# A change to a kernel

A Trainium2 kernel in Tile for eight cores. Each change is traced through the code before it is run; then its result is given, and at the end why.

## The inputs

From the reference program:

~~~python
kernel_name = 'mk_flamingo_gated_d2_seqx_r4_9e6c19'
~~~

The reference program's inputs, by name, type and shape, before any split over the cores:

~~~text
x: bfloat16 [4, 512, 256]
ctx_2048: bfloat16 [4, 512, 512]
g_xattn: bfloat16 [2]
g_ffn: bfloat16 [2]
L0_xattn_w_qkv: bfloat16 [768, 256]
L0_xattn_w_proj: bfloat16 [256, 256]
L0_xattn_b_proj: bfloat16 [256]
L0_ffn_Win: bfloat16 [256, 64]
L0_ffn_bin_: bfloat16 [64]
L0_ffn_W1: bfloat16 [64, 16]
L0_ffn_b1: bfloat16 [64, 16]
L0_ffn_W2: bfloat16 [64, 16]
L0_ffn_b2: bfloat16 [64]
L0_ffn_Wout: bfloat16 [64, 256]
L0_ffn_bout: bfloat16 [256]
L1_xattn_Wq: bfloat16 [256, 1024]
L1_xattn_Wkv: bfloat16 [512, 2048]
L1_xattn_null_kv: bfloat16 [2, 64]
L1_xattn_Wout: bfloat16 [1024, 256]
L1_xattn_ln_scale: bfloat16 [256]
L1_xattn_ln_bias: bfloat16 [256]
L1_ffn_Wg: bfloat16 [256, 8]
L1_ffn_bg: bfloat16 [8]
L1_ffn_W1: bfloat16 [8, 256, 1024]
L1_ffn_W2: bfloat16 [8, 1024, 256]
L1_ffn_W3: bfloat16 [8, 256, 1024]
~~~

## The kernel

This version passes the check below.

~~~python
from contextlib import ExitStack
import concourse.bass as bass
import concourse.tile as tile
from concourse import mybir, masks
from concourse.dve_ops import TENSOR_MUL_SAT
BF = mybir.dt.bfloat16
F32 = mybir.dt.float32
FH = mybir.dt.float16
I32 = mybir.dt.int32
U32 = mybir.dt.uint32
ACT = mybir.ActivationFunctionType
ALU = mybir.AluOpType
AX = mybir.AxisListType
ET = mybir.EngineType
PAIR = ("core_a", "core_b")
Z_LO, Z_HI = 1e-20, 1e30
BFMAX = 3.3895313892515355e38
GROUPS = [(0, 7), (7, 14), (14, 16)]
FORCE = False
SAFE = False
def input_shard_spec():
    return {"x": (PAIR, None, None), "ctx_2048": (PAIR, None, None)}
def forward(tc, ins, mine, outer, psO, psM, safe):
    nc = tc.nc
    DT = BF if safe else FH
    es = ExitStack()
    cst = es.enter_context(tc.sbuf_pool(name="cst", bufs=1))
    wk = es.enter_context(tc.sbuf_pool(name="wk", bufs=1))
    sm = es.enter_context(tc.sbuf_pool(name="sm", bufs=4))
    att_cm = tc.sbuf_pool(name="att", bufs=1)
    at = att_cm.__enter__()
    early_cm = tc.sbuf_pool(name="early", bufs=1, side="right")
    ea = early_cm.__enter__()
    psS_cm = tc.psum_pool(name="psS", bufs=2)
    psS = psS_cm.__enter__()
    mm = nc.tensor.matmul
    pe, ac, dv, gp = nc.tensor, nc.scalar, nc.vector, nc.gpsimd
    region = ExitStack()
    region.enter_context(tc.manual_schedule(engines={ET.PE, ET.Activation, ET.Pool}))
    zw = cst.tile([128, 512], BF, name="zw")
    dv.memset(zw[:], 0.0)
    split = [False]
    flip = [0]
    def mtag(bulk=False):
        if split[0]:
            return "m1" if bulk else "m0"
        flip[0] ^= 1
        return f"m{flip[0]}"
    def warm(k):
        if safe:
            return
        pt = psM.tile([128, 512], F32, name="pwarm", tag=mtag())
        for _ in range(k):
            mm(pt[:], zw[:, 0:128], zw[:], start=True, stop=True, skip_group_check=True)
    pid = nc.sync.partition_id()
    half = pid % 2
    xv = ins["x"][0].rearrange("(n t p) d -> n p t d", n=2, p=128)
    xin = cst.tile([128, 4, 256], BF, name="xin")
    ctx = ea.tile([128, 4, 512], BF, name="ctx")
    wqkv = ea.tile([128, 6, 256], BF, name="wqkv")
    wpr = ea.tile([128, 2, 256], BF, name="wpr")
    gg = cst.tile([128, 4], BF, name="gg")
    wsrc = ins["L0_xattn_w_qkv"].rearrange("(t p) d -> p t d", p=128)
    csrc = ins["ctx_2048"][0].rearrange("(t p) d -> p t d", p=128)
    nc.sync.dma_start(out=xin[:, 0:2, :], in_=xv[bass.ds(half, 1)].rearrange("o p t d -> p (o t) d"))
    nc.sync.dma_start(out=xin[:, 2:4, :], in_=xv[bass.ds(1 - half, 1)].rearrange("o p t d -> p (o t) d"))
    ac.dma_start(out=wqkv[:, 0:2, :], in_=wsrc[:, 0:2, :])
    ac.dma_start(out=ctx[:, :, 0:256], in_=csrc[:, :, 0:256])
    nc.sync.dma_start(out=ctx[:, :, 256:512], in_=csrc[:, :, 256:512])
    nc.sync.dma_start(out=wqkv[:, 2:6, :], in_=wsrc[:, 2:6, :])
    zc1 = cst.tile([128, 1], F32, name="zc1")
    dv.memset(zc1[:], 0.0)
    junk = cst.tile([128, 1], F32, name="junk")
    ac.activation(junk[:], zc1[:], ACT.Exp)
    wkv = ea.tile([128, 4, 2048], BF, name="wkv")
    for c0 in (0, 1024, 512, 1536):
        nc.sync.dma_start(out=wkv[:, :, c0:c0 + 512], in_=ins["L1_xattn_Wkv"].rearrange("(c p) f -> p c f", p=128)[:, :, c0:c0 + 512])
    nc.sync.dma_start(out=gg[:, 0:2], in_=ins["g_xattn"].partition_broadcast(128))
    nc.sync.dma_start(out=gg[:, 2:4], in_=ins["g_ffn"].partition_broadcast(128))
    nc.sync.dma_start(out=wpr[:], in_=ins["L0_xattn_w_proj"].rearrange("(t p) d -> p t d", p=128))
    def load(pool, name, shape, src, p0=None):
        t = pool.tile(shape, BF, name=name)
        nc.sync.dma_start(out=t[:], in_=src)
        return t
    win = load(cst, "win", [128, 2, 64], ins["L0_ffn_Win"].rearrange("(k p) m -> p k m", p=128))
    w1b = load(cst, "w1b", [64, 1024], ins["L0_ffn_W1"].rearrange("m h -> (m h)").partition_broadcast(64))
    w1k = cst.tile([65, 1024], BF, name="w1k")
    nc.sync.dma_start(out=w1k[64:65, :], in_=ins["L0_ffn_b1"].rearrange("m h -> (m h)").unsqueeze(0))
    w2c = load(cst, "w2c", [128, 8], ins["L0_ffn_W2"].rearrange("m h -> (m h)").rearrange("(j p) -> p j", p=128))
    binc = load(cst, "binc", [64, 1], ins["L0_ffn_bin_"].unsqueeze(1))
    b2c = load(cst, "b2c", [64, 1], ins["L0_ffn_b2"].unsqueeze(1))
    wo0 = load(cst, "wo0", [64, 256], ins["L0_ffn_Wout"][:, :])
    bo0 = load(cst, "bo0", [128, 256], ins["L0_ffn_bout"].partition_broadcast(128))
    bpr = load(cst, "bpr", [128, 256], ins["L0_xattn_b_proj"].partition_broadcast(128))
    wq1 = load(cst, "wq1", [128, 2, 1024], ins["L1_xattn_Wq"].rearrange("(k p) f -> p k f", p=128))
    nkr = load(ea, "nkr", [128, 64], ins["L1_xattn_null_kv"][0].partition_broadcast(128))
    nvb = load(cst, "nvb", [16, 64], ins["L1_xattn_null_kv"][1].partition_broadcast(16))
    lns = load(ea, "lns", [128, 256], ins["L1_xattn_ln_scale"].partition_broadcast(128))
    lnb = load(ea, "lnb", [128, 256], ins["L1_xattn_ln_bias"].partition_broadcast(128))
    wg = load(cst, "wg", [128, 2, 8], ins["L1_ffn_Wg"].rearrange("(k p) e -> p k e", p=128))
    bgb = load(cst, "bgb", [128, 8], ins["L1_ffn_bg"].partition_broadcast(128))
    wo1 = load(cst, "wo1", [128, 8, 256], ins["L1_xattn_Wout"].rearrange("(k p) d -> p k d", p=128))
    W1, W3, W2 = [], [], []
    for e in range(8):
        W1.append(load(cst, f"mw1_{e}", [128, 2, 1024], ins["L1_ffn_W1"][e].rearrange("(k p) h -> p k h", p=128)))
        if e < 4:
            W3.append(load(cst, f"mw3_{e}", [128, 2, 1024], ins["L1_ffn_W3"][e].rearrange("(k p) h -> p k h", p=128)))
    vaug = at.tile([128, 8, 16, 17], BF, name="vaug")
    ident = cst.tile([128, 128], BF, name="ident")
    masks.make_identity(nc, ident[:])
    identh = cst.tile([128, 128], FH, name="identh")
    dv.tensor_copy(identh[:], ident[:])
    nhalf = cst.tile([128, 4], F32, name="nhalf")
    dv.memset(nhalf[:], -0.5)
    ones = cst.tile([128, 128], BF, name="ones")
    dv.memset(ones[:], 1.0)
    zrow = cst.tile([1, 512], BF, name="zrow")
    dv.memset(zrow[:], 0.0)
    mask8 = cst.tile([128, 8], FH, name="mask8")
    mskt = cst.tile([128, 8], FH, name="mskt")
    gp.memset(mskt[:], 1.0)
    gp.affine_select(mskt[:], mskt[:], [[-16, 8]], ALU.is_ge, 0.0, base=0, channel_multiplier=1)
    gp.affine_select(mask8[:], mskt[:], [[16, 8]], ALU.is_ge, 0.0, base=15, channel_multiplier=-1)
    gp.memset(vaug[:, :, :, 16:17], 1.0)
    tg = cst.tile([128, 4], F32, name="tg")
    zall = cst.tile([128, 64], F32, name="zall")
    iof = cst.tile([128, 256], BF, name="iof")
    io8 = cst.tile([128, 8], F32, name="io8")
    ios = cst.tile([128, 2], F32, name="ios")
    onesh = cst.tile([128, 128], FH, name="onesh")
    ltrih = cst.tile([128, 128], FH, name="ltrih")
    rk0 = cst.tile([128, 256], BF, name="rk0")
    rk1 = cst.tile([128, 128], BF, name="rk1")
    def late_consts():
        gp.iota(iof[:], [[1, 256]], base=0, channel_multiplier=0, allow_small_or_imprecise_dtypes=True)
        gp.iota(io8[:], [[1, 8]], base=0, channel_multiplier=0, allow_small_or_imprecise_dtypes=True)
        gp.iota(ios[:], [[256, 2]], base=1, channel_multiplier=2, allow_small_or_imprecise_dtypes=True)
        gp.tensor_copy(onesh[:], ones[:])
        yield
        gp.affine_select(ltrih[:], onesh[:], [[1, 128]], ALU.is_gt, 0.0, base=0, channel_multiplier=-1)
        gp.tensor_tensor(rk1[:], ltrih[:], ltrih[:], ALU.add)
        gp.tensor_tensor(rk1[:], rk1[:], ident[:], ALU.add)
        yield
        gp.tensor_copy(rk0[:, 0:128], rk1[:])
        gp.tensor_scalar(rk0[:, 128:256], ones[:], 2.0, None, ALU.mult)
        yield
    def stats(src, eps):
        st = sm.tile([128, 6], F32, name="st")
        mv = sm.tile([128, 2], F32, name="mv")
        rs = sm.tile([128, 1], F32, name="rs")
        dv.bn_stats(st[:], src)
        dv.bn_aggr(mv[:], st[:])
        ve = sm.tile([128, 1], F32, name="ve")
        dv.tensor_scalar(ve[:], mv[:, 1:2], eps, None, ALU.add)
        gp.tensor_tensor(rs[:], ve[:], nhalf[:, 0:1], ALU.pow)
        return mv, rs
    def normalize(src, out, mvrs):
        mv, rs = mvrs
        dv.tensor_scalar(out, src, mv[:, 0:1], rs[:], ALU.subtract, ALU.mult)
    def transpose_to(dst_fn, srcs):
        dt = srcs[0].dtype
        pt = psM.tile([128, 8, 128], dt, name="pt", tag=mtag())
        for i, s in enumerate(srcs):
            pe.transpose(pt[:, i, :], s, (identh if dt == FH else ident)[:])
        dst_fn(pt[:, 0:len(srcs), :])
    wqT = ea.tile([128, 2, 512], BF, name="wqT")
    xn0 = ea.tile([128, 4, 256], FH, name="xn0")
    xnT = ea.tile([128, 2, 512], FH, name="xnT")
    ctxT = at.tile([128, 4, 512], BF, name="ctxT")
    qz = at.tile([128, 2, 4, 4, 128], DT, name="qz")
    kT = at.tile([128, 2, 512], DT, name="kT")
    wqT0 = ea.tile([128, 2, 256], BF, name="wqT0")
    q0 = [at.tile([128, 2, 128], DT, name=f"q0_{q}") for q in range(2)]
    def trans_wq():
        transpose_to(lambda p: ac.copy(wqT0[:], p.rearrange("p (k t) c -> p k (t c)", k=2)),
                     [wqkv[:, t, 128 * k:128 * k + 128] for k in range(2) for t in range(2)])
    def trans_wkv():
        transpose_to(lambda p: dv.tensor_copy(wqT[:], p.rearrange("p (k t) c -> p k (t c)", k=2)),
                     [wqkv[:, 2 + t, 128 * k:128 * k + 128] for k in range(2) for t in range(4)])
    def trans_ctx(c, eng):
        transpose_to(lambda p: eng(ctxT[:, c:c + 2, :], p.rearrange("p (c t) k -> p c (t k)", c=2)),
                     [ctx[:, t, 128 * (c + i):128 * (c + i) + 128] for i in range(2) for t in range(4)])
    def trans_x(tp):
        transpose_to(lambda p: dv.tensor_copy(xnT[:, :, 256 * tp:256 * tp + 256], p.rearrange("p (k t) q -> p k (t q)", k=2)),
                     [xn0[:, 2 * tp + t, 128 * k:128 * k + 128] for k in range(2) for t in range(2)])
    def q_proj(qt):
        pq = psM.tile([128, 2, 128], F32, name="pq", tag=mtag())
        for ft in range(2):
            for k in range(2):
                mm(pq[:, ft, :], wqT0[:, k, 128 * ft:128 * ft + 128], xnT[:, k, 128 * qt:128 * qt + 128], start=(k == 0), stop=(k == 1))
        dv.tensor_copy(q0[qt][:], pq[:])
    def q_mask(qt, f):
        g = f % 2
        return dv.tensor_tensor(qz[:, qt, f, :, :], q0[qt][:, f // 2, :].unsqueeze(1).to_broadcast([128, 4, 128]),
                                mask8[:, 4 * g:4 * g + 4].unsqueeze(2).to_broadcast([128, 4, 128]), ALU.mult)
    warm(9)
    trans_wq()
    trans_ctx(0, ac.copy)
    warm(4)
    sts = [stats(xin[:, t, :], 1e-5) for t in range(2)]
    for t in range(2):
        normalize(xin[:, t, :], xn0[:, t, :], sts[t])
    gp.tensor_copy(vaug[:, 0:4, :, 0:16], ctx[:, :, 256:512].rearrange("p t (h d) -> p t h d", d=16))
    trans_x(0)
    warm(1)
    q_proj(0)
    first = [q_mask(0, f) for f in range(4)][-1]
    warm(1)
    wpT = cst.tile([128, 2, 256], BF, name="wpT")
    xb0 = cst.tile([128, 2, 256], BF, name="xb0")
    gsc = cst.tile([128, 256], F32, name="gsc")
    gbi = cst.tile([128, 256], F32, name="gbi")
    def prep_x():
        trans_wkv()
        with tc.issue_after(first.ins):
            sts = [stats(xin[:, t, :], 1e-5) for t in range(2, 4)]
            for t in range(2, 4):
                normalize(xin[:, t, :], xn0[:, t, :], sts[t - 2])
        yield
        trans_x(1)
        yield
        for ft in range(2):
            pk = psM.tile([128, 512], F32, name="pk", tag=mtag())
            for k in range(2):
                mm(pk[:], wqT[:, k, 128 * ft:128 * ft + 128], xnT[:, k, :], start=(k == 0), stop=(k == 1))
            dv.tensor_copy(kT[:, ft, :], pk[:])
            yield
        for tp in range(2):
            pv = psM.tile([128, 2, 256], F32, name="pv", tag=mtag())
            for t in range(2):
                for k in range(2):
                    mm(pv[:, t, :], xnT[:, k, 256 * tp + 128 * t:256 * tp + 128 * t + 128], wqT[:, k, 256:512], start=(k == 0), stop=(k == 1))
            dv.tensor_copy(vaug[:, 4 + 2 * tp:6 + 2 * tp, :, 0:16], pv[:].rearrange("p t (h d) -> p t h d", d=16))
            yield
    w2s = cst.tile([128, 8, 64], BF, name="w2s")
    bo = cst.tile([128, 256], F32, name="bo")
    sTf = cst.tile([65, 128], DT, name="sTf")
    dv.memset(sTf[64:65, :], 1.0)
    def prep_w():
        q_proj(1)
        yield
        for f in range(4):
            q_mask(1, f)
        transpose_to(lambda p: dv.tensor_copy(wpT[:], p.rearrange("p (k t) c -> p k (t c)", k=2)),
                     [wpr[:, t, 128 * k:128 * k + 128] for k in range(2) for t in range(2)])
        yield
        gp.affine_select(w1k[0:64, :], w1b[:], [[1, 64], [0, 16]], ALU.is_equal, 0.0, base=0, channel_multiplier=-1)
        yield
        for t in range(2):
            dv.scalar_tensor_tensor(xb0[:, t, :], bpr[:], tg[:, 0:1], xin[:, t, :], ALU.mult, ALU.add)
        w2t = ea.tile([128, 8, 64], BF, name="w2t")
        gp.affine_select(w2t[:], w2c[:].unsqueeze(2).to_broadcast([128, 8, 64]), [[128, 8], [-16, 64]], ALU.is_ge, 0.0, base=0, channel_multiplier=1)
        gp.affine_select(w2s[:], w2t[:], [[-128, 8], [16, 64]], ALU.is_ge, 0.0, base=15, channel_multiplier=-1)
        yield
        dv.tensor_scalar(bo[:], bo0[:], tg[:, 2:3], None, ALU.mult)
        gp.tensor_scalar(gsc[:], lns[:], tg[:, 1:2], None, ALU.mult)
        gp.tensor_scalar(gbi[:], lnb[:], tg[:, 1:2], None, ALU.mult)
        yield
    k1T = at.tile([128, 8, 512], DT, name="k1T")
    v1 = at.tile([128, 4, 16, 65], DT, name="v1")
    wqn = cst.tile([128, 2, 16], DT, name="wqn")
    pns = {}
    nvx = cst.tile([16, 16, 65], BF, name="nvx")
    def kv1():
        gp.memset(v1[:, :, :, 64:65], 1.0)
        for b in range(2):
            for t in range(4 * b, 4 * b + 4):
                pk = psM.tile([128, 512], F32, name="pk", tag=mtag(True))
                for c in range(4):
                    mm(pk[:], wkv[:, c, 128 * t:128 * t + 128], ctxT[:, c, :], start=(c == 0), stop=(c == 3))
                dv.tensor_copy(k1T[:, t, :], pk[:])
                yield
            for kt in range(4):
                pk = psM.tile([128, 512], F32, name="pk", tag=mtag(True))
                for c in range(4):
                    if b == 1 and c == 2:
                        yield
                    mm(pk[:], ctxT[:, c, 128 * kt:128 * kt + 128], wkv[:, c, 1024 + 512 * b:1024 + 512 * b + 512], start=(c == 0), stop=(c == 3))
                dv.tensor_copy(v1[:, kt, 8 * b:8 * b + 8, 0:64], pk[:].rearrange("p (h d) -> p h d", d=64))
                yield
    def nullprep():
        wqt = ea.tile([128, 2, 16, 64], DT, name="wqt")
        gp.tensor_tensor(wqt[:, 0], wq1[:, 0, :].rearrange("p (h d) -> p h d", d=64), nkr[:].unsqueeze(1).to_broadcast([128, 16, 64]), ALU.mult)
        yield
        gp.tensor_tensor(wqt[:, 1], wq1[:, 1, :].rearrange("p (h d) -> p h d", d=64), nkr[:].unsqueeze(1).to_broadcast([128, 16, 64]), ALU.mult)
        yield
        for k in range(2):
            for g in range(4):
                with nc.allow_low_precision("fp16 weights"):
                    dv.tensor_reduce(wqn[:, k, 4 * g:4 * g + 4], wqt[:, k, 4 * g:4 * g + 4], AX.X, ALU.add)
                yield
        nvt = ea.tile([16, 16, 65], BF, name="nvt")
        gp.memset(nvt[:], 1.0)
        yield
        for h in range(16):
            gp.tensor_copy(nvt[:, h, 0:64], nvb[:])
        gp.affine_select(nvx[:], nvt[:], [[1, 16], [0, 65]], ALU.is_equal, 0.0, base=0, channel_multiplier=-1)
        yield
    if safe:
        idf = cst.tile([128, 128], F32, name="idf")
        dv.tensor_copy(idf[:], ident[:])
        selc = cst.tile([128, 4, 32], F32, name="selc")
        dv.memset(selc[:], 0.0)
        for g in range(4):
            dv.tensor_copy(selc[:, g, 0:32], idf[:, 32 * g:32 * g + 32])
        selh = cst.tile([128, 16], F32, name="selh")
        dv.tensor_tensor(selh[:], selc[:, 0, 0:16], selc[:, 1, 0:16], ALU.add)
        dv.tensor_tensor(selh[:], selh[:], selc[:, 2, 0:16], ALU.add)
        dv.tensor_tensor(selh[:], selh[:], selc[:, 3, 0:16], ALU.add)
        def neg_max_rows(mx, name):
            mp = cst.tile([128, 4, 32], F32, name="mp")
            dv.memset(mp[:], 0.0)
            for g in range(4):
                dv.tensor_scalar(mp[:, g, 0:16], mx, -1.0, None, ALU.mult)
            pm = psM.tile([128, 512], F32, name="pm", tag=mtag())
            mm(pm[:, 0:128], mp[:].rearrange("p a b -> p (a b)"), idf[:], start=True, stop=True)
            mT = cst.tile([128, 128], F32, name=name)
            dv.tensor_copy(mT[:], pm[:, 0:128])
            return mT
        def max0(qt):
            mx = cst.tile([128, 16], F32, name="mx0")
            for h in range(16):
                ft = h // 8
                S = psS.tile([128, 2, 512], F32, name="Sm", tag="s")
                q = qz[:, qt, h // 4, h % 4, :]
                mm(S[:, 0, :], q, ctxT[:, ft, :], start=True, stop=True)
                mm(S[:, 1, :], q, kT[:, ft, :], start=True, stop=True)
                dv.tensor_reduce(mx[:, h:h + 1], S[:].rearrange("p a b -> p (a b)"), AX.X, ALU.max)
            return neg_max_rows(mx[:], f"m0_{qt}")
        def max1(qt, q1):
            nl = cst.tile([128, 16], F32, name="nl")
            pn = psM.tile([128, 512], F32, name="pnm", tag=mtag())
            mm(pn[:, 0:16], pns[qt][:], idf[0:16, 0:16], start=True, stop=True)
            dv.tensor_copy(nl[:], pn[:, 0:16])
            mx = cst.tile([128, 16], F32, name="mx1")
            for t in range(8):
                for o in range(2):
                    S = psS.tile([128, 2, 512], F32, name="Sm", tag="s")
                    mm(S[:, 0, :], q1[:, t, o, :], k1T[:, t, :], start=True, stop=True)
                    dv.tensor_reduce(mx[:, 2 * t + o:2 * t + o + 1], S[:, 0, :], AX.X, ALU.max)
            dv.tensor_tensor(mx[:], mx[:], nl[:], ALU.max)
            return neg_max_rows(mx[:], f"m1_{qt}")
        M0, M1 = {}, {}
    OnL0 = {}
    OnL1 = {}
    q1s = {}
    def keys0(kt, ft):
        return ctxT[:, ft, 128 * kt:128 * kt + 128] if kt < 4 else kT[:, ft, 128 * (kt - 4):128 * (kt - 4) + 128]
    class Tile0:
        def __init__(s, qt, kp, f):
            s.qt, s.kp, s.f = qt, kp, f
        def scores(s):
            ft = s.f // 2
            s.S = psS.tile([128, 2, 512], F32, name="S", tag="s")
            for kk in range(2):
                mm(s.S[:, kk, :], keys0(2 * s.kp + kk, ft), qz[:, s.qt, s.f, :, :], start=True, stop=not safe, skip_group_check=safe)
                if safe:
                    for j in range(4):
                        h = 4 * s.f + j
                        mm(s.S[:, kk, 128 * j:128 * j + 128], selh[0:32, h:h + 1].to_broadcast([32, 128]), M0[s.qt][0:32, :],
                           start=False, stop=(j == 3), skip_group_check=True)
        def exp(s):
            s.P = at.tile([128, 2, 4, 128], BF, name="P", tag="P", bufs=3)
            ac.activation(s.P[:].rearrange("p a b c -> p (a b c)"), s.S[:].rearrange("p a b -> p (a b)"), ACT.Exp, scale=0.25)
        def av(s):
            qt, kp, f = s.qt, s.kp, s.f
            if kp == 0 and f == 0:
                O0[qt] = psO.tile([128, 16, 17], F32, name="O0", tag="o")
                mm(O0[qt][:].rearrange("p a b -> p (a b)"), zrow[:, 0:128], zrow[:, 0:272], start=True, stop=False, skip_group_check=True)
            O = O0[qt]
            for kk in range(2):
                for j in range(4):
                    mm(O[:, 4 * f + j, :], s.P[:, kk, j, :], vaug[:, 2 * kp + kk, 4 * f + j, :],
                       start=False, stop=(kp == 3 and f == 3 and kk == 1), skip_group_check=True)
            if kp == 3 and f == 3:
                zs = zall[:, 32 + 16 * qt:48 + 16 * qt]
                dv.tensor_copy(zs, O[:, :, 16])
                zc = sm.tile([128, 16], F32, name="zc")
                dv.reciprocal(zc[:], zs)
                OnL0[qt] = wk.tile([128, 16, 16], FH, name="On", bufs=2)
                dv.tensor_tensor(OnL0[qt][:], O[:, :, 0:16], zc[:].unsqueeze(2).to_broadcast([128, 16, 16]), ALU.mult)
    O0 = {}
    O1 = {}
    class Tile1:
        def __init__(s, qt, t):
            s.qt, s.t = qt, t
        def scores(s):
            q1 = q1s[s.qt]
            s.S = psS.tile([128, 4, 2, 128], F32, name="S1", tag="s")
            for kt in range(4):
                mm(s.S[:, kt, :, :], k1T[:, s.t, 128 * kt:128 * kt + 128], q1[:, s.t, :, :], start=True, stop=not safe, skip_group_check=safe)
                if safe:
                    for o in range(2):
                        h = 2 * s.t + o
                        mm(s.S[:, kt, o, :], selh[0:32, h:h + 1].to_broadcast([32, 128]), M1[s.qt][0:32, :],
                           start=False, stop=(o == 1), skip_group_check=True)
        def exp(s):
            if s.t == 0:
                pn = pns[s.qt]
                if safe:
                    pm = psM.tile([128, 512], F32, name="pnx", tag=mtag())
                    mm(pm[0:16, 0:128], idf[0:16, 0:16], pn[:], start=True, stop=False, skip_group_check=True)
                    mm(pm[0:16, 0:128], idf[0:16, 0:16], M1[s.qt][0:16, :], start=False, stop=True, skip_group_check=True)
                    pn = pm[0:16, 0:128]
                pnT[s.qt] = wk.tile([16, 128], BF, name="pnT")
                ac.activation(pnT[s.qt][:], pn if safe else pn[:], ACT.Exp, scale=0.125)
            s.P = at.tile([128, 4, 2, 128], BF, name="P1", tag="P", bufs=3)
            ac.activation(s.P[:].rearrange("p a b c -> p (a b c)"), s.S[:].rearrange("p a b c -> p (a b c)"), ACT.Exp, scale=0.125)
        def av(s):
            qt = s.qt
            s.open = (None, 0)
            if s.t == 0:
                OnL1[qt] = wk.tile([128, 16, 64], DT, name="On1")
            for o in range(2):
                h = 2 * s.t + o
                gi = [i for i, (a, b) in enumerate(GROUPS) if a <= h < b][0]
                a, b = GROUPS[gi]
                if h == a:
                    Ot = psO.tile([128, 512], F32, name="O1", tag="o")
                    O1[gi] = Ot
                    mm(Ot[:, 0:65 * (b - a)], pnT[qt][:], nvx[:, a:b, :], start=True, stop=False, skip_group_check=True)
                Ov = O1[gi][:, 0:65 * (b - a)].rearrange("p (h c) -> p h c", c=65)
                for kt in range(4):
                    mm(Ov[:, h - a, :], s.P[:, kt, o, :], v1[:, kt, h, :], start=False, stop=(h == b - 1 and kt == 3), skip_group_check=True)
                s.open = (gi, 65 * (b - a)) if h < b - 1 else (None, 0)
                if h == b - 1:
                    zs = zall[:, 16 * qt + a:16 * qt + b]
                    dv.tensor_copy(zs, Ov[:, :, 64])
                    zr = sm.tile([128, 7], F32, name="zr1")
                    dv.reciprocal(zr[:, 0:b - a], zs)
                    dv.tensor_tensor(OnL1[qt][:, a:b, :], Ov[:, :, 0:64], zr[:, 0:b - a].unsqueeze(2).to_broadcast([128, b - a, 64]), ALU.mult)
                    if gi < 2:
                        later(1, lambda gi=gi: out_transposes(qt, gi))
    pnT = {}
    OTs = {}
    BATCH = [(0, 3), (3, 7), (7, 8)]
    def out_transposes(qt, gi):
        if gi == 0:
            OTs[qt] = wk.tile([128, 8, 128], DT, name="OT")
        a, b = BATCH[gi]
        Onf = OnL1[qt][:].rearrange("p h d -> p (h d)")
        transpose_to(lambda p: dv.tensor_copy(OTs[qt][:, a:b, :], p), [Onf[:, 128 * k:128 * k + 128] for k in range(a, b)])
    x2bs = {}
    q1z = [at.tile([128, 8, 2, 128], DT, name=f"q1z{q}") for q in range(2)]
    for q in range(2):
        for o in range(2):
            gp.memset(q1z[q][64 - 64 * o:128 - 64 * o, :, o, :], 0.0)
    def mid(qt):
        O0T = wk.tile([128, 2, 128], FH, name="O0T")
        Of = OnL0[qt][:].rearrange("p h d -> p (h d)")
        transpose_to(lambda p: dv.tensor_copy(O0T[:], p), [Of[:, 0:128], Of[:, 128:256]])
        yield
        pp = psM.tile([128, 512], F32, name="pp", tag=mtag())
        for f in range(2):
            mm(pp[:, 0:256], O0T[:, f, :], wpT[:, f, :], start=(f == 0), stop=(f == 1))
        x1 = wk.tile([128, 256], F32, name="x1")
        dv.scalar_tensor_tensor(x1[:], pp[:, 0:256], tg[:, 0:1], xb0[:, qt, :], ALU.mult, ALU.add)
        sts = stats(x1[:], 1e-5)
        x1b = wk.tile([128, 256], F32, name="x1b")
        gp.tensor_tensor(x1b[:], x1[:], bo[:], ALU.add)
        xn = wk.tile([128, 256], FH, name="xn")
        normalize(x1[:], xn[:], sts)
        yield
        yield
        if qt == 1:
            yield
        xT = wk.tile([128, 2, 128], FH, name="xT")
        transpose_to(lambda p: dv.tensor_copy(xT[:], p), [xn[:, 0:128], xn[:, 128:256]])
        yield
        ps = psM.tile([128, 512], F32, name="ps", tag=mtag())
        for k in range(2):
            mm(ps[0:64, 0:128], win[:, k, :], xT[:, k, :], start=(k == 0), stop=(k == 1))
        dv.tensor_scalar(sTf[0:64, :], ps[0:64, 0:128], binc[:], None, ALU.add)
        yield
        hT = wk.tile([128, 8, 128], DT, name="hT")
        for jg in range(2):
            ph = psM.tile([128, 4, 128], F32, name="ph", tag=mtag())
            for j in range(4):
                mm(ph[:, j, :], w1k[:, 128 * (4 * jg + j):128 * (4 * jg + j) + 128], sTf[:], start=True, stop=True)
            dv.tensor_scalar(hT[:, 4 * jg:4 * jg + 4, :], ph[:], 0.0, None, ALU.max)
            yield
        pg = psM.tile([128, 512], F32, name="pgf", tag=mtag())
        for j in range(8):
            mm(pg[0:64, 0:128], w2s[:, j, :], hT[:, j, :], start=(j == 0), stop=(j == 7))
        gT = wk.tile([64, 128], DT, name="gT")
        dv.tensor_scalar(gT[:], pg[0:64, 0:128], b2c[:], None, ALU.add)
        yield
        po = psM.tile([128, 512], F32, name="po", tag=mtag())
        mm(po[:, 0:256], gT[:], wo0[:], start=True, stop=True)
        x2 = wk.tile([128, 256], F32, name="x2")
        dv.scalar_tensor_tensor(x2[:], po[:, 0:256], tg[:, 2:3], x1b[:], ALU.mult, ALU.add)
        sts = stats(x2[:], 1e-5)
        x2bs[qt] = wk.tile([128, 256], F32, name="x2b", bufs=2)
        gp.tensor_tensor(x2bs[qt][:], x2[:], gbi[:], ALU.add)
        xn2 = wk.tile([128, 256], FH, name="xn2")
        normalize(x2[:], xn2[:], sts)
        yield
        yield
        if qt == 1:
            yield
        xT2 = wk.tile([128, 2, 128], FH, name="xT2")
        transpose_to(lambda p: dv.tensor_copy(xT2[:], p), [xn2[:, 0:128], xn2[:, 128:256]])
        yield
        q1 = q1z[qt]
        for t4 in range(2):
            pq = psM.tile([128, 4, 128], F32, name="pq1", tag=mtag())
            for t in range(4):
                for k in range(2):
                    mm(pq[:, t, :], wq1[:, k, 128 * (4 * t4 + t):128 * (4 * t4 + t) + 128], xT2[:, k, :], start=(k == 0), stop=(k == 1))
            for o in range(2):
                r = slice(64 * o, 64 * o + 64)
                (ac.copy if o else dv.tensor_copy)(q1[r, 4 * t4:4 * t4 + 4, o, :], pq[r])
            if t4 == 0:
                yield
        pn = psM.tile([128, 512], F32, name="pn", tag=mtag())
        for k in range(2):
            mm(pn[0:16, 0:128], wqn[:, k, :], xT2[:, k, :], start=(k == 0), stop=(k == 1))
        pns[qt] = wk.tile([16, 128], F32, name="pns", bufs=2)
        dv.tensor_copy(pns[qt][:], pn[0:16, 0:128])
        q1s[qt] = q1
        if safe:
            M1[qt] = max1(qt, q1)
        yield
    T = {}
    def tail(qt):
        pp = psM.tile([128, 512], F32, name="pp1", tag=mtag())
        for k in range(7):
            mm(pp[:, 0:256], OTs[qt][:, k, :], wo1[:, k, :], start=(k == 0), stop=False)
        out_transposes(qt, 2)
        mm(pp[:, 0:256], OTs[qt][:, 7, :], wo1[:, 7, :], start=False, stop=True)
        mv, rs = stats(pp[:, 0:256], 1e-6)
        a1 = wk.tile([128, 256], F32, name="a1")
        dv.scalar_tensor_tensor(a1[:], pp[:, 0:256], mv[:, 0:1], gsc[:], ALU.subtract, ALU.mult)
        x3 = wk.tile([128, 256], F32, name="x3")
        dv.scalar_tensor_tensor(x3[:], a1[:], rs[:], x2bs[qt][:], ALU.mult, ALU.add)
        yield
        X = wk.tile([128, 256], FH, name="X", bufs=2)
        normalize(x3[:], X[:], stats(x3[:], 1e-5))
        yield
        XT = wk.tile([128, 2, 128], FH, name="XT")
        transpose_to(lambda p: dv.tensor_copy(XT[:], p), [X[:, 0:128], X[:, 128:256]])
        x3b = wk.tile([128, 256], F32, name="x3b", bufs=2)
        yield
        pl = psM.tile([128, 512], F32, name="pl", tag=mtag())
        for k in range(2):
            mm(pl[:, 0:8], XT[:, k, :], wg[:, k, :], start=(k == 0), stop=(k == 1))
        lg = sm.tile([128, 8], F32, name="lg")
        dv.tensor_tensor(lg[:], pl[:, 0:8], bgb[:], ALU.add)
        mx = sm.tile([128, 8], F32, name="mx")
        ix = sm.tile([128, 8], U32, name="ix")
        dv.max_with_indices(mx[:], ix[:], lg[:])
        ixf = sm.tile([128, 2], F32, name="ixf")
        dv.tensor_copy(ixf[:], ix[:, 0:2])
        oh1 = sm.tile([128, 8], F32, name="oh1")
        dv.tensor_scalar(oh1[:], io8[:], ixf[:, 0:1], None, ALU.is_equal)
        oh2 = sm.tile([128, 8], F32, name="oh2")
        dv.tensor_scalar(oh2[:], io8[:], ixf[:, 1:2], None, ALU.is_equal)
        M = sm.tile([128, 8], BF, name="M")
        dv.tensor_tensor(M[:], oh1[:], oh2[:], ALU.add)
        dm = sm.tile([128, 1], F32, name="dm")
        dv.tensor_tensor(dm[:], mx[:, 0:1], mx[:, 1:2], ALU.subtract)
        th = sm.tile([128, 1], F32, name="th")
        ac.activation(th[:], dm[:], ACT.Tanh, scale=0.5)
        yield
        w1 = sm.tile([128, 1], F32, name="w1")
        dv.tensor_scalar(w1[:], th[:], 0.5, 0.5, ALU.mult, ALU.add)
        w2 = sm.tile([128, 1], F32, name="w2")
        dv.tensor_scalar(w2[:], th[:], -0.5, 0.5, ALU.mult, ALU.add)
        w8 = sm.tile([128, 8], F32, name="w8")
        dv.tensor_scalar(w8[:], oh1[:], w1[:], None, ALU.mult)
        dv.scalar_tensor_tensor(w8[:], oh2[:], w2[:], w8[:], ALU.mult, ALU.add)
        dv.scalar_tensor_tensor(x3b[:], X[:], tg[:, 3:4], x3[:], ALU.mult, ALU.add)
        T[qt] = (X, x3b, M, w8)
        yield
    def moe():
        mo = es.enter_context(tc.sbuf_pool(name="mo", bufs=1, reuse_waits="tile"))
        X, x3b, M, w8 = ([T[q][i] for q in range(2)] for i in range(4))
        gts = [mo.tile([128, 256], BF, name=f"g{i}") for i in range(5)]
        for t in gts:
            gp.memset(t[:], 0.0)
        split[0] = True
        pc = psM.tile([128, 512], F32, name="pc", tag=mtag(True))
        for t in range(2):
            mm(pc[0:1, 0:8], ones[:, 0:1], M[t][:], start=(t == 0), stop=(t == 1))
        pr = psM.tile([128, 512], F32, name="pr", tag=mtag())
        mm(pr[:, 0:8], ltrih[:], M[0][:], start=True, stop=True, skip_group_check=True)
        mm(pr[:, 8:16], ltrih[:], M[1][:], start=True, stop=False, skip_group_check=True)
        mm(pr[:, 8:16], ones[:], M[0][:], start=False, stop=True, skip_group_check=True)
        cn = sm.tile([1, 16], I32, name="cn")
        cf = sm.tile([1, 8], F32, name="cf")
        dv.tensor_scalar(cn[:, 0:8], pc[0:1, 0:8], 1.0, 256.0, ALU.max, ALU.min)
        dv.tensor_scalar(cf[:], pc[0:1, 0:8], 128.5, 255.0, ALU.is_gt, ALU.mult)
        dv.tensor_scalar(cn[:, 8:16], cf[:], 1.0, None, ALU.add)
        WHY = "clamped to 1..256 on the vector engine"
        def load_counts(ey, o):
            _, v = nc.values_load_multi_w_load_instructions(cn[0:1, o:o + 8], engines=(ey,), min_val=1, max_val=256,
                                                            skip_runtime_bounds_check_because=WHY)
            return v
        def set_shapes(eng, o, dims):
            for i in range(0, 8, 4):
                eng.move_shape([eng.shape_register(o + i + k) for k in range(4)], dims[i:i + 4])
        pos = sm.tile([128, 2, 8], F32, name="pos")
        sw = mo.tile([128, 2, 8, 256], BF, name="sw")
        for t in range(2):
            dv.scalar_tensor_tensor(pos[:, t, :], pr[:, 8 * t:8 * t + 8], 1.0, M[t][:], ALU.add, ALU.mult)
            dv.tensor_scalar(pos[:, t, :], pos[:, t, :], -1.0, None, ALU.add)
        def gather_matrix(e):
            for t in range(2):
                (dv if e < 2 else gp).tensor_scalar(sw[:, t, e, :], iof[:], pos[:, t, e:e + 1], w8[t][:, e:e + 1], ALU.is_equal, ALU.mult)
        gather_matrix(0)
        set_shapes(pe, 0, [[(1, v)] for v in load_counts(ET.PE, 0)])
        set_shapes(ac, 0, [[(1, v)] for v in load_counts(ET.Activation, 0)])
        set_shapes(dv, 8, [[(1, v)] for v in load_counts(ET.DVE, 0)])
        po = psM.tile([128, 2, 256], F32, name="pout", tag=mtag(True))
        mm(po[:].rearrange("p a b -> p (a b)"), zrow[:, 0:128], zrow[:, 0:512], start=True, stop=False, skip_group_check=True)
        xsr = [mo.tile([128, 2, 256], BF, name=f"xs{i}") for i in range(3)]
        pys, ys, sTs, codes = {}, {}, {}, {}
        def gather(e):
            rp, ra = pe.shape_register(e), ac.shape_register(e)
            pg = psM.tile([128, 2, 256], F32, name="pg", tag=mtag())
            for k in range(2):
                for t in range(2):
                    mm(pg[:, k, :].shape_from_register(rp), X[t][:, 128 * k:128 * k + 128], sw[:, t, e, :].shape_from_register(rp),
                       start=(k == 0 and t == 0), stop=(k == 1 and t == 1), skip_group_check=True)
            for k in range(2):
                ac.activation(xsr[e % 3][:, k, :].shape_from_register(ra), pg[:, k, :].shape_from_register(ra), ACT.Copy)
        def scatter_matrix(e):
            pp = psM.tile([128, 512], F32, name="pcode", tag=mtag())
            mm(pp[:, 0:256], M[0][:, e:e + 1].to_broadcast([128, 128]), rk0[:], start=True, stop=False, skip_group_check=True)
            mm(pp[:, 128:256], M[1][:, e:e + 1].to_broadcast([128, 128]), rk1[:], start=False, stop=True, skip_group_check=True)
            sTs[e] = mo.tile([128, 2, 256], BF, name="sT", bufs=3)
            codes[e] = pp
        def scatter_half(e, a):
            dv.tensor_scalar(sTs[e][:, a, :], codes[e][:, 0:256], ios[:, a:a + 1], None, ALU.is_equal)
        def hidden(u):
            e, j = divmod(u, 8)
            rp, ra, rd = pe.shape_register(e), ac.shape_register(e), dv.shape_register(8 + e)
            H = psS.tile([128, 2, 256], F32, name="H", tag="h")
            for a, W in enumerate((W1, W3)):
                for k in range(2):
                    mm(H[:, a, :].shape_from_register(rp), W[e][:, k, 128 * j:128 * j + 128], xsr[e % 3][:, k, :].shape_from_register(rp),
                       start=(a == 0 and k == 0), stop=(a == 1 and k == 1), skip_group_check=True)
            s1 = mo.tile([128, 256], BF, name="s1", bufs=4)
            ac.activation(s1[:].shape_from_register(ra), H[:, 0, :].shape_from_register(ra), ACT.Silu)
            dv.custom_op(TENSOR_MUL_SAT, out=gts[u % 5][:].shape_from_register(rd), in0=s1[:].shape_from_register(rd), in1=H[:, 1, :].shape_from_register(rd), s0=BFMAX, s1=-BFMAX)
        def down(u):
            e, j = divmod(u, 8)
            if j == 0:
                pys[e] = psO.tile([128, 2, 256], F32, name="py", tag="o")
            py, g, w = pys[e], gts[u % 5], W2[e][:, j, :]
            r2 = pe.shape_register(8 + e)
            mm(py[:, 0, :], g[:, 0:128], w, start=(j == 0), stop=False, skip_group_check=True)
            mm(py[:, 1, :].shape_from_register(r2), g[:, 128:256], w.shape_from_register(r2),
               start=False, stop=(j == 7), skip_group_check=True)
            if j == 7:
                ys[e] = mo.tile([128, 2, 256], BF, name="y", bufs=2)
                ac.copy(ys[e][:, 0, :], py[:, 0, :])
                ra2 = ac.shape_register(8 + e)
                ac.activation(ys[e][:, 1, :].shape_from_register(ra2), py[:, 1, :].shape_from_register(ra2), ACT.Copy)
        def scatter(e):
            r2 = pe.shape_register(8 + e)
            for a in range(2):
                for t in range(2):
                    o, r = po[:, t, :], ys[e][:, a, :]
                    if a == 1:
                        o, r = (v.shape_from_register(r2) for v in (o, r))
                    mm(o, sTs[e][:, a, 128 * t:128 * t + 128], r, start=False, stop=(e == 7 and a == 1 and t == 1), skip_group_check=True)
        gather_matrix(1)
        gather(0)
        LAG = 3
        for u in range(64 + LAG):
            e, j = divmod(u, 8)
            if u < 64:
                hidden(u)
                if u == 1:
                    set_shapes(pe, 8, [[(1, v)] for v in load_counts(ET.PE, 8)])
                    set_shapes(ac, 8, [[(1, v)] for v in load_counts(ET.Activation, 8)])
                if j == 0 and e < 6:
                    gather_matrix(e + 2)
            if u >= LAG:
                down(u - LAG)
            if e < 8:
                if j == 1 and e < 7:
                    gather(e + 1)
                if j == 3:
                    scatter_matrix(e)
                if j in (4, 6):
                    scatter_half(e, (j - 4) // 2)
                if j == 6 and e > 0:
                    scatter(e - 1)
        scatter(7)
        for t in range(2):
            dv.scalar_tensor_tensor(mine[:, t, :], po[:, t, :], tg[:, 3:4], x3b[t][:], ALU.mult, ALU.add)
    due = []
    step = [0]
    def later(k, fn):
        due.append((step[0] + k, fn))
    def drain(g):
        for _ in g:
            pass
    def advance(g, k=1):
        for _ in range(k):
            next(g, None)
    gx, gw, gk, gn, gl = prep_x(), prep_w(), kv1(), nullprep(), late_consts()
    gm = [mid(0), mid(1)]
    gt = [tail(0), tail(1)]
    tiles = [Tile0(q, kp, f) for q in range(2) for kp in range(4) for f in range(4)] + [Tile1(q, t) for q in range(2) for t in range(8)]
    n = len(tiles)
    def open_late():
        early_cm.__exit__(None, None, None)
        la = es.enter_context(tc.sbuf_pool(name="late", bufs=1, side="right", reuse_waits="tile"))
        for e in range(8):
            if e >= 4:
                W3.append(load(la, f"mw3_{e}", [128, 2, 1024], ins["L1_ffn_W3"][e].rearrange("(k p) h -> p k h", p=128)))
            W2.append(load(la, f"mw2_{e}", [128, 8, 256], ins["L1_ffn_W2"][e].rearrange("(k p) d -> p k d", p=128)))
    if safe:
        drain(gx)
        M0[0] = max0(0)
        M0[1] = max0(1)
    split[0] = True
    starts = {0: gx, 8: gw, 17: gm[0], 32: gm[1], 41: gt[0]}
    cur = [gx]
    tiles[0].scores()
    tiles[1].scores()
    for i in range(n):
        step[0] = i
        cur[0] = starts.get(i, cur[0])
        if i == 36:
            drain(gk)
            drain(gn)
            open_late()
            split[0] = False
        tiles[i].exp()
        need = {32: gm[0], 40: gm[1]}.get(i + 2)
        if need is not None:
            tiles[i].av()
            drain(need)
            tiles[i + 2].scores()
        else:
            if i + 2 < n:
                tiles[i + 2].scores()
            if 32 <= i < 40:
                advance(cur[0])
            tiles[i].av()
        for d in [d for d in due if d[0] <= i]:
            due.remove(d)
            d[1]()
        if i == 1:
            trans_ctx(2, dv.tensor_copy)
        elif i == 3:
            advance(cur[0])
            ac.activation(tg[:], gg[:], ACT.Tanh)
        else:
            advance(cur[0])
        if i > 8:
            advance(gl)
        if i > 12:
            advance(gn)
        if 4 <= i < 32:
            if i % 2 or i < 8:
                advance(gk)
        elif 32 <= i < 36:
            advance(gk, 2)
        if i == 16:
            drain(gw)
    for d in due:
        d[1]()
    ac.activation(junk[:], zc1[:], ACT.Silu)
    drain(gt[0])
    next(gt[1])
    ptw = psS.tile([128, 512], F32, name="ptw", tag="s")
    for _ in range(8):
        mm(ptw[:], zw[:, 0:128], zw[:], start=True, stop=True, skip_group_check=True)
    drain(gt[1])
    ptw = psS.tile([128, 512], F32, name="ptw", tag="s")
    for _ in range(4):
        mm(ptw[:], zw[:, 0:128], zw[:], start=True, stop=True, skip_group_check=True)
    flag = None
    if not safe:
        zk = cst.tile([128, 64], F32, name="zk")
        gp_ok = cst.tile([128, 64], F32, name="zok")
        gp.tensor_scalar(zk[:], zall[:], Z_LO, None, ALU.is_ge)
        gp.tensor_scalar(gp_ok[:], zall[:], Z_HI, None, ALU.is_le)
        gp.tensor_tensor(zk[:], zk[:], gp_ok[:], ALU.mult)
        zm = cst.tile([128, 1], BF, name="zm")
        dv.tensor_reduce(zm[:], zk[:], AX.X, ALU.min)
        pf = psM.tile([128, 512], F32, name="pf", tag=mtag())
        mm(pf[0:1, 0:1], zm[:], ones[:, 0:1], start=True, stop=True)
        flag = outer.tile([1, 1], I32, name="flag")
        dv.tensor_scalar(flag[:], pf[0:1, 0:1], 1e9 if FORCE else 127.5, None, ALU.is_lt)
    att_cm.__exit__(None, None, None)
    psS_cm.__exit__(None, None, None)
    psS = es.enter_context(tc.psum_pool(name="psH", bufs=4))
    region.close()
    with tc.manual_schedule(engines={ET.PE, ET.Activation, ET.DVE}):
        moe()
    es.close()
    return flag
def kernel(tc, ins, outs):
    nc = tc.nc
    ins = {k: v[tuple([slice(None)] * len(v.shape))] for k, v in ins.items()}
    out = outs[0][:, :, :]
    with (tc.sbuf_pool(name="outer", bufs=1) as outer,
          tc.psum_pool(name="psO", bufs=2) as psO, tc.psum_pool(name="psM", bufs=1) as psM):
        mine = outer.tile([128, 2, 256], BF, name="mine")
        flag = forward(tc, ins, mine, outer, psO, psM, False)
        if SAFE:
            fv = nc.values_load(flag[0:1, 0:1], min_val=0, max_val=1)
            with tc.If(fv == 1):
                forward(tc, ins, mine, outer, psO, psM, True)
        with tc.sbuf_pool(name="fin", bufs=1) as fin:
            every = fin.tile([128, 8, 2, 256], BF, name="every")
            ov = out.rearrange("b (h t p) d -> p (b h) t d", h=2, p=128)
            with tc.collective(replica_groups=[list(range(8))], shared_outs=[every[:]], sems=1) as cc:
                (recv,) = cc.sems
                cc.remote_dma_broadcast_einops(every[:], mine[:], remote_sem=recv, repeat="R p t d -> S p R t d")
                cc.wait_inc(recv, 16, acquire=[every[:]])
            nc.sync.dma_start(out=ov[:, 0:4], in_=every[:, 0:4])
            nc.scalar.dma_start(out=ov[:, 4:8], in_=every[:, 4:8])
~~~

## The check

Each version is built for the chip and then run in the instruction-level simulator with its race detector on. The run must end, and the outputs must be finite and agree with the reference within bounds. A version can fail by a data race, a semaphore race, a deadlock, NaN or inf, wrong values, a read of memory that it has not written, or a refusal by the build. The simulator fills memory that was never written with NaN and refuses most reads of bytes that still belong to an earlier tile. Tile gives a tile its slot at its first write; tiles of one tag take their slots in the order in which the code first writes them, while other ready work may be reordered; a deadlock over slots is found when the kernel is built.

## Change 1, to the kernel above

~~~diff
--- before.py
+++ after.py
@@ -16,8 +16,8 @@
 Z_LO, Z_HI = 1e-20, 1e30
 BFMAX = 3.3895313892515355e38
 GROUPS = [(0, 7), (7, 14), (14, 16)]
-FORCE = False
-SAFE = False
+FORCE = True
+SAFE = True
 def input_shard_spec():
     return {"x": (PAIR, None, None), "ctx_2048": (PAIR, None, None)}
 def forward(tc, ins, mine, outer, psO, psM, safe):
~~~

### Trace

1. The diff, hunk by hunk.
- `FORCE` False to True: alters only the threshold in `dv.tensor_scalar(flag[:], ..., 1e9 if FORCE else 127.5, None, ALU.is_lt)`. It touches `flag`, a [1,1] I32 tile in `outer`.
- `SAFE` False to True: `kernel` now runs `values_load(flag)` and, under `tc.If(fv == 1)`, a second `forward(..., True)`. This adds `idf, selc, selh, mp, mx0, m0_*, nl, mx1, m1_*`, the functions `max0`/`max1`, and DT = BF for `qz, kT, q0, k1T, v1`. It uses psM tags m0/m1, the psS tag s and psO again.

2. Is the branch taken? `pf[0:1,0:1]` sums 128 values of `zm`, each 0 or 1, so it is at most 128. 128 < 1e9 gives 1, and `fv == 1` holds. The flag is written on VectorE before the load, and the tile sits in `outer`, which outlives `forward`. The safe pass therefore executes on every core, whatever the data.

3. Does SBUF still fit? The attention phase after `open_late` holds the most. Bytes per partition with 32-byte rounding:
- cst without the flag temporaries: 79264
- wk: 22016
- sm: 3072
- at: 50560 (vaug 4352, ctxT 4096, qz 8192, kT 2048, q0 1024, k1T 8192, v1 8320, P 6144, q1z 8192)
- late: 49152
- outer: 1056

That is 205120. Safe extras: idf 512, selc 512, selh 64, mp 512, four M tiles 2048, mx0, nl and mx1 192, together 3840. The total is 208960, against about 208 KiB = 212992 (the Trainium skill's SBUF page: 224 KiB less 16 KiB of scratch). It fits by about 3,900. The first pass closes its pools (`early`, `att` and `psS` by `__exit__`, the rest with `es.close()`) before the second opens them.

4. PSUM: psO 2 banks, psM m0 and m1 2 banks, psS two slots of [128,2,512] F32 = 4 banks. The sum is 8. `Sm` has the same shape and tag s. Closed.

5. New operands. `mm(S[...], selh[0:32, h:h+1].to_broadcast([32,128]), M0[...][0:32,:])` is fp32 by fp32 with both operands starting at partition 0. `mm(pn[0:16...], idf[0:16,0:16])` has the same form. `neg_max_rows` clears all 128 columns of `mp` before filling 16 of every 32. VectorE reads one PSUM operand in each `tensor_reduce`. No illegal operand appears.

6. Who writes what `max0` reads? It is called here:
`drain(gx)`, `M0[0] = max0(0)`, `M0[1] = max0(1)`.
Its reads are `qz[:, qt, h // 4, h % 4, :]`, `ctxT[:, ft, :]` with ft = h // 8 in 0..1, and `kT[:, ft, :]`.
- `ctxT` chunks 0 and 1: `trans_ctx(0, ac.copy)` fills 0:2. Chunks 2:4 come only at i == 1, but `max0` does not touch them. Closed.
- `kT`: both ft halves are written in `prep_x`, which `drain(gx)` completes. Closed.

7. `qz` with qt = 0, trips h = 0, 7, 15: slices (0,0), (1,3), (3,3). `q_mask(0, f)` for f 0..3 is issued before, after `q_proj(0)`. Closed.

8. `qz` with qt = 1, trip h = 0: slice `qz[:, 1, 0, 0, :]`. The only writer of that half is `q_mask(1, f)` in `prep_w`, from `q0[1]`, which `q_proj(1)` writes in the same generator. Is `gw` advanced before `max0(1)`? `gw = prep_w()` only creates the generator. Its first advance follows from `starts = {0: gx, 8: gw, ...}`, so at i = 8 inside the loop, and `drain(gw)` comes at i == 16. Both are later in program text than `max0(1)`. `prep_x` contains no `q_proj(1)`.

9. Could dependency tracking move the later write ahead? The read is traced before the write, so the tracked edge is write-after-read: `q_mask(1, 0)` must follow the `max0(1)` matmuls. PE is also under `manual_schedule`. The matmul must therefore read 256 bytes per partition at h = 0 that this `qz` tile never received, and likewise at h = 1 to 15. `qz` has its slot from `q_mask(0, 0)`, so those bytes are either unwritten or left from a tile of the first pass.

10. Remaining places. `max1(qt, q1)` runs at the end of `mid`, after `pns` and `q1z` are written. It reads `k1T[:, t]` for all t in 0..7, whose writers are in `kv1`. `max1(0)` runs at the latest by the drain at i = 30. Advances of `gk` at i = 4..7 and odd i up to 29 give 15, and the four b = 1 key groups need at most 12. Closed.

11. Ranking: the read of `qz[:, 1]` in `max0(1)` is certain on every schedule, comes at the start of the safe pass, and precedes any numerical effect. Space and operands show no refusal. The forecast is a read of memory not written by its tile.

Verdict before the run: it reads memory that it has not written, or goes out of bounds (chance of passing: 8 in 100).

### Result

The version read memory that it had not written, or went out of bounds.

~~~text
concourse.bass_interp.WorkerFailure: Worker process crashed during simulation: 1 (exit code 1), 2 (exit code 1), 3 (exit code 1), 4 (exit code 1), 5 (exit code 1), 6 (exit code 1), 7 (exit code 1), 8 (exit code 1)
Worker 1 raised RuntimeError: Attempt to read data for sbuf tensor qz_2840 (id: 424) accessed memory that's potentially conflicting with
- qz_242 (line 170, id: 66)
- sT_2524 (line 631, id: 349)
~~~

## Trying a fix

Step 8 found this fault. The reader `qz_2840` is likely the safe pass's `qz`, read by `max0(1)`; the listed `qz_242` and `sT_2524` are then first-pass tiles whose bytes it never overwrote. `prep_w` must supply `q_proj(1)` and the `q_mask(1, f)` calls first, but stop before its reads of `tg`, which is written at `i == 3`.

~~~diff
--- before.py
+++ after.py
@@ -716,4 +716,5 @@
     if safe:
         drain(gx)
+        advance(gw, 2)
         M0[0] = max0(0)
         M0[1] = max0(1)
~~~

Two advances of `gw` trace `q_proj(1)`, all four `q_mask(1, f)` and the `wpT` transposes; their inputs are already loaded or written. The reads of `tg` remain for `i` of 8 and later. No tile is added, so the peak stays 208960 bytes. `max1(0)` waits for `exp` of tile 30 to free a score slot, which ScalarE can run independently. What remains at risk is the never-run rest of the safe pass, its numbers included. Chance of passing: 77 in 100.

The patched version passed the check.

The run confirms that the safe pass builds, runs and agrees with the reference; the patched version was not run on a chip. The patch cures the fault: `max0(1)` now reads masked queries that belong to its own pass, and both switches stay on. In the safe pass it gives up interleaving `q_proj(1)` and the masks with the tile loop. The `wpT` transposes move forward with them, though `max0` does not need them.

## Why change 1 failed

The deciding rule is the check's own: most reads of bytes that still belong to an earlier tile are refused, the matmul reads in `max0(1)` among them, and a slot gained through `q_mask(0, f)` does not make the other half of `qz` written. In the kernel before the change, `SAFE = False` kept `max0` out of the program.

By the code a chip would be harmed: `M0[1]` would be built from stale bytes, so the shift protecting `exp` would be wrong. A shift shared by all keys cancels in the softmax, so a finite shift does damage only where it is wrong enough to cause overflow, underflow or lost precision. How large that damage would be was not run.

The trace in hindsight. The forecast was right. Steps 8 and 9 decided it. Step 9 left open "either unwritten or left from a tile of the first pass"; the message settles it as bytes that still belong to earlier tiles.

Recounted and confirmed: 205120, 3840 and 208960 bytes, 8 banks, 256 bytes per slice.

The counts of step 10 hold, but a latest time for the reader cannot show that the writers come first; the time of the call itself is needed. `max1(0)` runs on the thirteenth advance of `mid(0)`, at i = 29, before that trip's `advance(gk)`, so 14 have happened. The need of 12 is still met, at i = 23.

Step 5 misquotes one call: the code has `mm(pn[:, 0:16], pns[qt][:], idf[0:16, 0:16], start=True, stop=True)`, whose output covers all 128 partitions, not `pn[0:16...]`. Both its inputs are fp32 and start at partition 0, so the step's conclusion stands.

The pass of the patched version bears out steps 3 to 5 on space, PSUM and operands, and step 10 on `max1`.

To carry over. When a switch enables a branch that was never built, list each slice its early code reads, and check that the generator writing it has been advanced past the write, in program text, before that read.
